# A change to a kernel

A Trainium2 kernel in raw Bass. Each change is traced through the code before it is run; then its result is given, and at the end why.

## The inputs

The reference program's inputs, by name, type and shape:

~~~text
L0_attn_x: float32 [8, 512, 128]
L0_attn_Wq: float32 [128, 128]
L0_attn_Wk: float32 [128, 128]
L0_attn_Wv: float32 [128, 128]
L0_ffn_gate_w: float32 [32, 128]
L0_ffn_e_bias: float32 [32]
L0_ffn_up_w: float32 [32, 64, 128]
L0_ffn_down_w: float32 [32, 128, 64]
L0_ffn_shared_up_w: float32 [256, 128]
L0_ffn_shared_down_w: float32 [128, 256]
~~~

## The kernel

This version passes the check below. Parts that the changes do not touch are left out, as marked.

~~~python
from contextlib import ExitStack
import concourse.bass as bass
import numpy as np
from concourse import mybir
F32 = mybir.dt.float32
F32R = mybir.dt.float32r
ALU = mybir.AluOpType
ACT = mybir.ActivationFunctionType
AXX = mybir.AxisListType.X
P = 128
B, T, D = 8, 512, 128
TT = T // P
NT = B * TT
H, HD = 16, 8
QUAD = 4
NQ = H // QUAD
NE, EI = 32, 64
SI = 256
NG, GE = 8, 4
TOPG, TOPK = 4, 6
ROUTED_SCALE = 2.5
SLICES = NE * EI // P
EPS = P // EI
NSH = SI // P
PARTS = 3
VW = 32
LOW, MARK = -3.0e38, 3.0e38
EPS_LN = 1e-5
TWO_ONES = np.array([0x3F803F80], np.uint32).view(np.float32)[0]
UNITS = B * SLICES
STEPS = B * NQ
COPIES = 4
ROWS = COPIES * HD
SC_ROWS = ROWS + 1
ST_ROWS = ROWS + 3
SIDE = 64
TILES = TT * QUAD
GATES = 4
RING = 2
RELUS = 4
STORES = 8
LOADS = 4
MAXES = 2
LAG = 2
AHEAD = 12
FIRST_AHEAD = 8
SC_HEAD = (1, 0, 3, 2)
SC_AT = {}
def place_scores():
    at = TILES + FIRST_AHEAD
    for u in range(UNITS):
        due = min(TILES * (u // TT + 1) + AHEAD + (u % TT + 1) * QUAD, TILES * STEPS)
        left = max(0, due - at)
        if u < TT:
            left = min(left, QUAD + 1)
        for h in range(QUAD):
            n = -(-left // (QUAD - h))
            SC_AT[u, h] = list(range(at, at + n))
            at += n
            left -= n
    assert at == TILES * STEPS
place_scores()
def build(nc, x, wqT, wkT, wvT, gateT, e_bias, upT, down, shared_upT, shared_down, rope, ident_d,
          expert_rows, head_rows, out):
    ctx = ExitStack()
    with ctx:
        def sb(name, shape, dt=F32):
            return ctx.enter_context(nc.sbuf_tensor(name, shape, dt))
        def sem(name):
            return ctx.enter_context(nc.semaphore(name))
        q_dram = nc.dram_tensor("q_stack", (H, COPIES, HD, B * T), F32).ap()
        k_dram = nc.dram_tensor("k_stack", (H, COPIES, HD, B * T), F32).ap()
        gate_dram = nc.dram_tensor("gate_rows", (B * NE, T), F32).ap()
# ... lines 74 to 79 left out
        ident = sb("ident", [P, P])
        gate_at = sb("gate_at", [P, RING, GATES, T])
        x_in = gate_at[:].rearrange("p r g t -> p (r g t)").rearrange("p (n d) -> p n d", d=D)
        stats = sb("stats", [P, NT, 6]); mv = sb("mv", [P, NT, 2])
        ln = sb("ln", [P, 4, NT])
        qk32 = sb("qk32", [P, 2, B * T])
        stacks = sb("stacks", [P, NQ, 2, 2, T], F32R)
        qk_parts = sb("qk_parts", [P, 2, 2, T], F32R)
        x_res = sb("x_res", [P, TT, D])
        v_aug = sb("v_aug", [P, 2, TT, H, VW])
        probs = sb("probs", [P, 2, QUAD, T])
        xn = probs[:].rearrange("p a h t -> p (a h t)").rearrange("p (t d) -> p t d", d=D)
        relu = sb("relu", [P, RELUS, T])
# ... lines 93 to 95 left out
        gates = sb("gates", [P, TT, NE])
        gT = sb("gT", [NE, T])
        att_sb = sb("att_sb", [P, T])
        rec = sb("rec", [P, TT * QUAD])
        att_y = sb("att_y", [P, TT, NQ, QUAD * HD])
        y = sb("y", [P, 2, T])
        nmax = sb("nmax", [P, 2, TILES])
        n_parts = sb("n_parts", [P, 2, 2, 2 * TT], F32R)
        m_parts = sb("m_parts", [2 * TILES, P], F32R)
        sig = sb("sig", [P, NT, NE])
        sc = sb("sc", [P, TT, NE]); tmp = sb("tmp", [P, TT, NE])
        pair = sb("pair", [P, 6, TT, NG])
        gsc = sb("gsc", [P, TT, NG + TOPG]); gtop = sb("gtop", [P, TT, 8])
        gmark = sb("gmark", [P, TT, NG + TOPG])
        msk = sb("msk", [P, TT, NE + 2]); etop = sb("etop", [P, TT, 8]); emark = sb("emark", [P, TT, NE + 2])
        wsum = sb("wsum", [P, 2, TT])
        bank = [ctx.enter_context(nc.psum_tensor(n, [P, 512], F32))
                for n in ("sc0", "sc1", "st0", "st1", "pv", "upb", "tr", "acc")]
        qk_b = (bank[4], bank[7])
        sc_b, st_b, pv_b, up_b, tr_b, acc_b = bank[0:2], bank[2:4], bank[4], bank[5], bank[6], bank[7]
        x_ld = [sem(f"x_ld{i}") for i in range(B)]
        id_ld = sem("id_ld"); w_ld = sem("w_ld"); w2_ld = sem("w2_ld"); x_res_ld = sem("x_res_ld")
        st_ld = [sem(f"st_ld{j}") for j in range(NQ)]
        m_ld = [sem(f"m_ld{j}") for j in range(NQ)]
        gate_ld = [sem(f"gate_ld{i}") for i in range(RING)]
        stored = sem("stored"); gate_stored = sem("gate_stored"); y_stored = sem("y_stored")
        set_ready = sem("set_ready")
        link = sem("link"); var_ready = sem("var_ready"); std_ready = sem("std_ready"); inv_ready = sem("inv_ready")
        xn_ready = sem("xn_ready"); xn_pool = sem("xn_pool"); xnT_psum = sem("xnT_psum"); xnT_ready = sem("xnT_ready")
        lg_psum = sem("lg_psum"); lgT_ready = sem("lgT_ready"); logit_ready = sem("logit_ready"); sig_ready = sem("sig_ready")
        route_step = sem("route_step"); gates_ready = sem("gates_ready"); gT_ready = sem("gT_ready")
        proj_ready = sem("proj_ready"); qk32_ready = sem("qk32_ready")
        hi_ready = sem("hi_ready"); lo_ready = sem("lo_ready")
        s_done = sem("s_done"); s_read = sem("s_read")
        n_hi = sem("n_hi"); n_lo = sem("n_lo"); m_turned = sem("m_turned"); m_ready = sem("m_ready")
        t_done = sem("t_done"); probs_ready = sem("probs_ready")
        pv_done = sem("pv_done"); att_ready = sem("att_ready"); att_turned = sem("att_turned")
        rec_ready = sem("rec_ready"); atty_ready = sem("atty_ready")
        v_done = sem("v_done"); v_ready = sem("v_ready")
        gate_turned = sem("gate_turned")
        up_done = sem("up_done"); relu_ready = sem("relu_ready")
        gated_ready = sem("gated_ready"); g_ready = sem("g_ready")
        sh_done = sem("sh_done"); sh_relu = sem("sh_relu"); sh_ready = sem("sh_ready")
        down_done = sem("down_done"); shdown_done = sem("shdown_done")
        sum_ready = sem("sum_ready"); y_ready = sem("y_ready")
        V_UNIT, SH_UNIT, GATE_UNIT = 3, (7, 11), 12
        MAX_KT, ATT_KT = 1, 2
        CUT_SLOT = 0
        SHDOWN_UNIT = (4, 5)
        SQUARE_UNIT = (8, 13)
        SPLIT_UNIT = (5, 6, 7, 8)
        SUM_UNIT, Y_UNIT = 2, 4
        DVE_LN, POOL_LN = (0, 1, 2), (3, 4, 5, 6, 7)
        LN_GROUPS = (slice(0, TT), slice(TT, NT // 2), slice(NT // 2, NT))
        LOGITS = ((0,), (1, 2, 3), (4, 5, 6, 7))
        NW1 = 5
        ROUTE_AT = (0, 2, 5, 7, 9, 11, 13, 15, 18, 20)
        ROUTE_PIECES, ROUTE_STEPS = len(ROUTE_AT) - 1, ROUTE_AT[-1]
        PRELUDE = [("warm", 32), ("x", 0), ("warm", 6), ("q", 0), ("k", 0), ("logits", 0), ("warm", 36), ("x", 1),
                   ("warm", 6), ("q", 1), ("k", 1), ("x", 2), ("x", 3), ("q", 2), ("k", 2), ("warm", 20),
                   ("std", 2), ("sig", 0)]
        BESIDE = [("q", 3), ("k", 3), ("logits", 1), ("x", 4), ("logits_out", 1), ("q", 4), ("k", 4), ("v", 0),
                  ("x", 5), ("shared", 0), ("q", 5), ("shared", 1), ("k", 5), ("gate", 0)]
        BEHIND = [("x", 6), ("q", 6), ("k", 6), ("x", 7), ("logits", 2), ("q", 7), ("k", 7), ("logits_out", 2)]
        ROUTE_FROM = 2
        Q_COPIES, K_COPIES = ((0, 1), (2, 3)), ((0, 2), (1, 3))
        def head_at(i):
            h = SC_HEAD[i % QUAD]
            return h % 2, h // 2, i // QUAD
        def turn_b(i):
            return up_b if i in (0, 2) else tr_b
        def max_column(i):
            side, pr, qt = head_at(i)
            return side * (2 * TT) + pr * TT + qt
        def wait(eng, semaphore, count):
            if count > 0:
                eng.wait_ge(semaphore, count)
        block = ctx.enter_context(nc.Block())
        @block.sync
        def _(sp):
            def load_x(i):
                sp.dma_start(x_in[:, i * TT:(i + 1) * TT, :],
                             x[i * T:(i + 1) * T, :].rearrange("(t p) d -> p t d", p=P)).then_inc(x_ld[i], 16)
            def store_parts(b):
                t_at = slice(b * T, (b + 1) * T)
                for w, dram, copies in ((0, q_dram, Q_COPIES), (1, k_dram, K_COPIES))[:2 if b else 1]:
                    for part, ready in ((0, hi_ready), (1, lo_ready)):
                        sp.wait_ge(ready, b * 2 + w + 1)
                        for c in copies[part]:
                            sp.dma_start(dram[:, c, :, t_at], qk_parts[:, w, part, :].bitcast(F32)
                                         ).then_inc(stored, 16)
            def load_stack(b, j):
                t_at = slice(b * T, (b + 1) * T)
                sp.wait_ge(stored, (b + 1) * (STORES * 16))
                for w, dram in ((0, q_dram), (1, k_dram)):
                    rows = dram[j * QUAD:(j + 1) * QUAD, :, :, t_at].rearrange("(r e) c d t -> e (c d) r t", e=2)
                    for e in range(2):
                        sp.dma_start(stacks[e * SIDE:e * SIDE + ROWS, j, w, :, :].bitcast(F32), rows[e]
                                     ).then_inc(st_ld[j], 16)
            def load_max(s):
                sp.wait_ge(m_ready, s + 1)
                for e in range(2):
                    row = e * SIDE + SC_ROWS
                    sp.dma_start(stacks[row:row + 2, s % NQ, 0, :, :].rearrange("o r (q t) -> o (r q) t", t=P)
                                 .bitcast(F32), m_parts[e * TILES:(e + 1) * TILES, :].bitcast(F32)
                                 ).then_inc(m_ld[s % NQ], 16)
            def store_gates(b):
                sp.wait_ge(gT_ready, b + 1)
                sp.dma_start(gate_dram[b * NE:(b + 1) * NE, :], gT[:]).then_inc(gate_stored, 16)
            def load_gates(group):
                b, j = group // NQ, group % NQ
                if j == 0:
                    sp.wait_ge(gate_stored, (b + 1) * 16)
                wait(sp, g_ready, (group - RING + 1) * GATES)
                for e in range(EPS):
                    sp.dma_start(gate_at[e * EI:(e + 1) * EI, group % RING, :, :],
                                 gate_dram[b * NE:(b + 1) * NE, :].rearrange("(j n e) t -> j e n t", n=GATES, e=EPS)[j, e]
                                 .partition_broadcast(EI)).then_inc(gate_ld[group % RING], 16)
            def load_residual(b):
                wait(sp, sum_ready, b)
                sp.dma_start(x_res[:], x[b * T:(b + 1) * T, :].rearrange("(t p) d -> p t d", p=P)
                             ).then_inc(x_res_ld, 16)
            def store_y(b):
                sp.wait_ge(y_ready, b + 1)
                sp.dma_start(out[b * T:(b + 1) * T, :].rearrange("(t p) d -> p t d", p=P),
                             y[:, 1, :].rearrange("p (t d) -> p t d", d=D)).then_inc(y_stored, 16)
# ... lines 222 to 246 left out
            for s in range(STEPS):
# ... lines 248 to 258 left out
                if b + 1 < B:
                    sp.wait_ge(t_done, (s + 1) * TILES)
                    load_stack(b + 1, j)
            store_y(B - 1)
            sp.wait_ge(y_stored, B * 16)
        @block.gpsimd
        def _(pool):
            def set_rows(quads):
                for e in range(2):
                    at = slice(e * SIDE + ROWS, (e + 1) * SIDE)
                    for w in range(2):
                        last = nc.gpsimd.memset(stacks[at, quads, w].bitcast(F32), float(w))
                last.then_inc(set_ready, 1)
            def set_v(i, count):
                nc.gpsimd.memset(v_aug[:, i], 0.0).then_inc(set_ready, 1)
                pool.wait_ge(set_ready, count)
                nc.gpsimd.memset(v_aug[:, i, :, :, HD:HD + 1], 1.0).then_inc(set_ready, 1)
            def split(b, k):
                w, part = k // 2, k % 2
                src = qk32[:, w, b * T:(b + 1) * T]
                if part == 0:
                    pool.wait_ge(qk32_ready, (b - 1) * 2 + w + 1)
                    pool.wait_ge(stored, b * (STORES * 16))
                    nc.gpsimd.tensor_copy(qk_parts[:, w, 0, :], src).then_inc(hi_ready, 1)
                else:
                    pool.wait_ge(hi_ready, b * 2 + w + 1)
                    nc.gpsimd.tensor_tensor(qk_parts[:, w, 1, :], src, qk_parts[:, w, 0, :].bitcast(F32),
                                            ALU.subtract).then_inc(lo_ready, 1)
            def square(b, i):
                pool.wait_ge(sh_relu, b * NSH + i + 1)
                nc.gpsimd.tensor_tensor(sh[:, i, :], sh[:, i, :], sh[:, i, :], ALU.mult).then_inc(sh_ready, 1)
            def gating(u):
                group = u // GATES
                pool.wait_ge(relu_ready, u + 1)
                if u % GATES == 0:
                    pool.wait_ge(gate_ld[group % RING], (group // RING + 1) * (EPS * 16))
                nc.gpsimd.tensor_tensor(gated[:, u % 2, :], gate_at[:, group % RING, u % GATES, :],
                                        relu[:, u % RELUS, :], ALU.mult).then_inc(gated_ready, 1)
                wait(pool, down_done, u - 1)
                pool.wait_ge(gated_ready, u + 1)
                nc.gpsimd.tensor_tensor(g[:, u % 2, :], gated[:, u % 2, :], relu[:, u % RELUS, :],
                                        ALU.mult).then_inc(g_ready, 1)
            def finish(b):
                pool.wait_ge(sum_ready, b + 1)
                pool.wait_ge(atty_ready, (b + 1) * NQ)
                wait(pool, y_stored, b * 16)
                nc.gpsimd.tensor_tensor(y[:, 1, :], y[:, 0, :], att_y[:].rearrange("p t j c -> p (t j c)"),
                                        ALU.add).then_inc(y_ready, 1)
            set_rows(slice(0, 2))
            pool.wait_ge(set_ready, 1)
            pool.wait_ge(xn_ready, 1)
            set_v(0, 2)
            for i in POOL_LN:
                pool.wait_ge(inv_ready, 1 if i < B // 2 else 2)
                for t in range(i * TT, (i + 1) * TT):
                    last = nc.gpsimd.tensor_scalar(xn[:, t, :], x_in[:, t, :], mv[:, t, 0:1], ln[:, 1, t:t + 1],
                                                   ALU.subtract, ALU.mult)
                last.then_inc(xn_pool, 1)
            pool.wait_ge(xn_pool, len(POOL_LN))
            set_rows(slice(2, 4))
            pool.wait_ge(set_ready, 4)
            for k in range(4):
                split(1, k)
            set_v(1, 5)
            for i in range(NSH):
                square(0, i)
            for u in range(UNITS):
                b, n = u // SLICES, u % SLICES
                gating(u)
                if n in SPLIT_UNIT and b + 2 < B:
# ... lines 329 to 335 left out
        def _(act):
            def std(i):
                act.wait_ge(var_ready, i + 1)
                nc.scalar.activation(ln[:, 1, LN_GROUPS[i]], ln[:, 0, LN_GROUPS[i]], ACT.Sqrt).then_inc(std_ready, 1)
            def rotate(i, w):
                act.wait_ge(proj_ready, i * 2 + w + 1)
                scale = fac[:, i * 2 + w:i * 2 + w + 1]
                if i == 0:
                    nc.scalar.activation(qk_parts[:, w, 0, :], qk_b[w][:], ACT.Copy, scale=scale
                                         ).then_inc(hi_ready, 1)
                else:
                    nc.scalar.activation(qk32[:, w, i * T:(i + 1) * T], qk_b[w][:], ACT.Copy, scale=scale
                                         ).then_inc(qk32_ready, 1)
            def store_first_k(part):
                act.wait_ge((hi_ready, lo_ready)[part], 2)
                for c in K_COPIES[part]:
                    act.dma_start(k_dram[:, c, :, 0:T], qk_parts[:, 1, part, :].bitcast(F32)).then_inc(stored, 16)
            def router_scores(i):
                act.wait_ge(logit_ready, i + 1)
                batches = LOGITS[i]
                tiles = slice(batches[0] * TT, (batches[-1] + 1) * TT)
                n = len(batches)
                nc.scalar.activation(sig[:, tiles, :].rearrange("p (b t) e -> p t b e", t=TT),
                                     st_b[i > 0][:, 0:TT * n * NE].rearrange("p (t b e) -> p t b e", t=TT, b=n),
                                     ACT.Sigmoid).then_inc(sig_ready, 1)
            def logits_evac(i):
                act.wait_ge(lg_psum, i)
                rows = len(LOGITS[i]) * NE
                nc.scalar.activation(gated[0:rows, i - 1, :], st_b[0][0:rows, :], ACT.Copy).then_inc(lgT_ready, 1)
            def v_out(b):
                act.wait_ge(v_done, b + 1)
                if b < 2:
                    act.wait_ge(set_ready, (3, 6)[b])
                wait(act, pv_done, (b - 1) * SLICES)
                src = (tr_b if b else up_b)[:]
                nc.scalar.activation(v_aug[:, b % 2, :, :, 0:HD],
                                     src.rearrange("p (t h d) -> p t h d", t=TT, h=H),
                                     ACT.Copy).then_inc(v_ready, 1)
            def shared_relu(b, i):
                act.wait_ge(sh_done, b * NSH + i + 1)
                wait(act, shdown_done, (b - 1) * NSH + i + 1)
                nc.scalar.activation(sh[:, i, :], (tr_b if b else up_b)[:], ACT.Relu).then_inc(sh_relu, 1)
            def max_rows(s):
                act.wait_ge(m_turned, s + 1)
                if s:
                    act.wait_ge(m_ld[(s - 1) % NQ], ((s - 1) // NQ + 1) * (MAXES * 16))
                nc.scalar.activation(m_parts[:], tr_b[0:2 * TILES, 0:P], ACT.Copy).then_inc(m_ready, 1)
            def gate_out(b):
                act.wait_ge(gate_turned, b + 1)
                wait(act, gate_stored, b * 16)
                nc.scalar.activation(gT[:, :], tr_b[0:NE, :], ACT.Copy).then_inc(gT_ready, 1)
            def exponent(u, h):
                act.wait_ge(t_done, u * QUAD + h + 1)
                if h == 0:
                    wait(act, pv_done, u - 1)
                nc.scalar.activation(probs[:, u % 2, h, :], st_b[h % 2][:], ACT.Exp).then_inc(probs_ready, 1)
            def relu_out(u):
                act.wait_ge(up_done, u + 1)
                wait(act, g_ready, u - RELUS + 1)
                nc.scalar.activation(relu[:, u % RELUS, :], up_b[:], ACT.Relu).then_inc(relu_ready, 1)
            def att_evac(q):
                act.wait_ge(pv_done, (q + 1) * TT)
                wait(act, att_turned, q)
                nc.scalar.activation(att_sb[:], pv_b[:], ACT.Copy).then_inc(att_ready, 1)
            std(0)
            act.wait_ge(w_ld, NW1 * 16)
            for kind, i in PRELUDE + BESIDE + [("max", 0)] + BEHIND:
                if kind == "x":
# ... lines 404 to 424 left out
                elif kind == "v":
                    v_out(0)
                elif kind == "shared":
                    shared_relu(0, i)
            for u in range(UNITS):
                b, n, kt, q = u // SLICES, u % SLICES, u % TT, u // TT
                exponent(u, 0)
                exponent(u, 1)
                if u:
                    relu_out(u - 1)
                exponent(u, 2)
                exponent(u, 3)
                if kt == 0 and q:
                    att_evac(q - 1)
                if kt == MAX_KT and q + 1 < STEPS:
                    max_rows(q + 1)
                if b + 1 < B:
                    if n == V_UNIT:
# ... lines 443 to 450 left out
        def _(dve):
            done = [0]
            def then(ins):
                done[0] += 1
                ins.then_inc(link, 1)
                dve.wait_ge(link, done[0])
            def stats_of(tiles):
                for t in range(tiles.start, tiles.stop):
                    if t % TT == 0:
                        dve.wait_ge(x_ld[t // TT], 16)
                    last = nc.vector.bn_stats(stats[:, t, :], x_in[:, t, :])
                then(last)
                for t in range(tiles.start, tiles.stop):
                    last = nc.vector.bn_aggr(mv[:, t, :], stats[:, t, :])
                then(last)
                nc.vector.tensor_scalar_add(ln[:, 0, tiles], mv[:, tiles, 1], EPS_LN).then_inc(var_ready, 1)
            def invert(i):
                tiles = LN_GROUPS[i]
                dve.wait_ge(std_ready, i + 1)
                l4 = [ln[:, k, tiles] for k in range(4)]
                then(nc.vector.reciprocal(l4[2], l4[1]))
                then(nc.vector.tensor_tensor(l4[3], l4[0], l4[2], ALU.mult))
                then(nc.vector.tensor_tensor(l4[2], l4[3], l4[1], ALU.add))
                then(nc.vector.tensor_scalar(l4[3], l4[2], 0.5, None, ALU.mult))
                return nc.vector.reciprocal(l4[1], l4[3])
            def normalise(i):
                for t in range(i * TT, (i + 1) * TT):
                    last = nc.vector.tensor_scalar(xn[:, t, :], x_in[:, t, :], mv[:, t, 0:1], ln[:, 1, t:t + 1],
                                                   ALU.subtract, ALU.mult)
                last.then_inc(xn_ready, 1)
            def first_low(w):
                dve.wait_ge(hi_ready, w + 1)
                nc.vector.scalar_tensor_tensor(qk_parts[:, w, 1, :], qk_b[w][:], fac[:, w:w + 1],
                                               qk_parts[:, w, 0, :].bitcast(F32), ALU.mult, ALU.subtract
                                               ).then_inc(lo_ready, 1)
            def route(b, piece):
                count = [ROUTE_AT[piece]]
                def then(ins):
                    count[0] += 1
                    ins.then_inc(route_step, 1)
                    dve.wait_ge(route_step, b * ROUTE_STEPS + count[0])
# ... lines 492 to 538 left out
                elif piece == 8:
                    then(nc.vector.reciprocal(wsum[:, 0, :], wsum[:, 1, :]))
                    then(nc.vector.tensor_scalar(wsum[:, 1, :], wsum[:, 0, :], ROUTED_SCALE, None, ALU.mult))
                    wait(dve, gate_turned, b)
                    nc.vector.tensor_tensor(gates[:], tmp[:],
                                            wsum[:, 1, :].unsqueeze(2).to_broadcast([P, TT, NE]), ALU.mult
                                            ).then_inc(gates_ready, 1)
                assert count[0] == ROUTE_AT[piece + 1]
            def row_max(tile):
                s, i = tile // TILES, tile % TILES
                dve.wait_ge(s_done, tile + 1)
                if i == 0:
                    wait(dve, n_lo, s - 1)
                at = max_column(i)
                nc.vector.tensor_reduce(out=nmax[:, s % 2, at:at + 1], in_=sc_b[i % 2][:],
                                        op=ALU.max, axis=AXX, negate=True).then_inc(s_read, 1)
            def cut_max(s):
                dve.wait_ge(s_read, (s + 1) * TILES)
                wait(dve, m_turned, s)
                src = nmax[:, s % 2, :].rearrange("p (e c) -> p e c", e=2)
                nc.vector.tensor_copy(n_parts[:, :, 0, :], src).then_inc(n_hi, 1)
                dve.wait_ge(n_hi, s + 1)
                nc.vector.tensor_tensor(n_parts[:, :, 1, :], src, n_parts[:, :, 0, :].bitcast(F32), ALU.subtract
                                        ).then_inc(n_lo, 1)
            def att_out(q):
                j = q % NQ
                dve.wait_ge(att_turned, q + 1)
                if j == 0:
                    wait(dve, y_ready, q // NQ)
                a4 = tr_b[:].rearrange("p (n c) -> p n c", c=VW)
                nc.vector.reciprocal(rec[:].unsqueeze(2), a4[:, :, HD:HD + 1]).then_inc(rec_ready, 1)
                dve.wait_ge(rec_ready, q + 1)
                nc.vector.tensor_tensor(att_y[:, :, j, :].rearrange("p t (h d) -> p t h d", d=HD),
                                        a4[:, :, 0:HD].rearrange("p (t h) d -> p t h d", h=QUAD),
                                        rec[:].rearrange("p (t h) -> p t h", h=QUAD).unsqueeze(3)
                                        .to_broadcast([P, TT, QUAD, HD]), ALU.mult).then_inc(atty_ready, 1)
            def add_residual(b):
                dve.wait_ge(x_res_ld, (b + 1) * 16)
                dve.wait_ge(down_done, (b + 1) * SLICES)
                wait(dve, y_ready, b)
                nc.vector.tensor_tensor(y[:, 0, :], acc_b[:], x_res[:].rearrange("p t d -> p (t d)"),
                                        ALU.add).then_inc(sum_ready, 1)
            nc.vector.memset(gsc[:, :, NG:], LOW)
            nc.vector.memset(msk[:, :, NE:], LOW)
            stats_of(LN_GROUPS[0])
            then(invert(0))
            normalise(0)
            stats_of(LN_GROUPS[1])
            first_low(0)
            first_low(1)
            then(invert(1))
# ... lines 590 to 619 left out
        def _(pe):
            def transpose_x(i):
                if i in DVE_LN:
                    pe.wait_ge(xn_ready, DVE_LN.index(i) + 1)
                else:
                    pe.wait_ge(xn_pool, POOL_LN.index(i) + 1)
                if i >= 2:
                    pe.wait_ge(xnT_ready, i - 1 if i < 4 else i)
                if i == 6:
                    pe.wait_ge(m_ready, 1)
                for t in range(TT):
                    last = nc.tensor.transpose(turn_b(i)[:, t * P:(t + 1) * P], xn[:, i * TT + t, :], ident[:])
                last.then_inc(xnT_psum, 1)
            def project(i, w):
                pe.wait_ge(xnT_ready, i + 1)
                if i == 1:
                    pe.wait_ge(lo_ready, w + 1)
                elif i:
                    pe.wait_ge(qk32_ready, (i - 2) * 2 + w + 1)
                nc.tensor.matmul(qk_b[w][:], (wq, wk)[w][:], xnT[:, i * T:(i + 1) * T],
                                 start=True, stop=True).then_inc(proj_ready, 1)
            def warm(n):
                for _ in range(n):
                    nc.tensor.transpose(sc_b[0][:, 0:P], ident[:], ident[:])
# ... lines 644 to 659 left out
            def logits_transpose(i):
                pe.wait_ge(lgT_ready, i)
                if i > 1:
                    pe.wait_ge(sig_ready, i)
                rows = len(LOGITS[i]) * NE
                for t in range(TT):
                    m = nc.tensor.transpose(st_b[1][:, t * rows:(t + 1) * rows], gated[0:rows, i - 1, t * P:(t + 1) * P],
                                            ident[0:rows, 0:rows])
                m.then_inc(logit_ready, 1)
            def make_v(b):
                for t in range(TT):
                    m = nc.tensor.matmul((tr_b if b else up_b)[:, t * P:(t + 1) * P],
                                         xnT[:, b * T + t * P:b * T + (t + 1) * P], wv[:], start=True, stop=True)
                m.then_inc(v_done, 1)
            def shared_up(b, i):
                nc.tensor.matmul((tr_b if b else up_b)[:], sup[:, i * P:(i + 1) * P], xnT[:, b * T:(b + 1) * T],
                                 start=True, stop=True).then_inc(sh_done, 1)
            def gate_transpose(b):
                pe.wait_ge(gates_ready, b + 1)
                for t in range(TT):
                    m = nc.tensor.transpose(tr_b[0:NE, t * P:(t + 1) * P], gates[:, t, :], ident[:])
                m.then_inc(gate_turned, 1)
            def max_transpose(s):
                pe.wait_ge(n_lo, s + 1)
                nc.tensor.transpose(tr_b[0:2 * TILES, 0:P],
                                    n_parts[:].rearrange("p e k c -> p (e k c)").bitcast(F32), ident[:]
                                    ).then_inc(m_turned, 1)
            def att_transpose(q):
                pe.wait_ge(att_ready, q + 1)
                for t in range(TT):
                    m = nc.tensor.transpose(tr_b[:, t * P:(t + 1) * P], att_sb[:, t * P:(t + 1) * P], ident[:])
                m.then_inc(att_turned, 1)
            def score(tile):
                s, i = tile // TILES, tile % TILES
                side, pr, qt = head_at(i)
                rows = slice(side * SIDE, side * SIDE + SC_ROWS)
                if i == 0:
                    pe.wait_ge(st_ld[s % NQ], (s // NQ + 1) * (LOADS * 16))
                    if s in (0, 2):
                        pe.wait_ge(set_ready, (1, 4)[s // 2])
                wait(pe, s_read, tile - 1)
                nc.tensor.matmul(sc_b[i % 2][:], stacks[rows, s % NQ, 0, pr, qt * P:(qt + 1) * P],
                                 stacks[rows, s % NQ, 1, pr, :], start=True, stop=True).then_inc(s_done, 1)
            def weights_product(u, h):
                j, kt = u // TT % NQ, u % TT
                side, pr = h % 2, h // 2
                rows = slice(side * SIDE, side * SIDE + ST_ROWS)
                if kt == 0 and h == 0:
                    pe.wait_ge(m_ld[j], (u // SLICES + 1) * (MAXES * 16))
                wait(pe, probs_ready, u * QUAD + h - 1)
                nc.tensor.matmul(st_b[h % 2][:], stacks[rows, j, 1, pr, kt * P:(kt + 1) * P],
                                 stacks[rows, j, 0, pr, :], start=True, stop=True).then_inc(t_done, 1)
            def pv(u):
                b, j, kt = u // SLICES, u // TT % NQ, u % TT
                if u % SLICES == 0:
                    pe.wait_ge(v_ready, b + 1)
                pe.wait_ge(probs_ready, (u + 1) * QUAD)
                if kt == 0:
                    wait(pe, att_ready, u // TT)
                for h in range(QUAD):
                    m = nc.tensor.matmul(pv_b[h * VW:(h + 1) * VW, :], v_aug[:, b % 2, kt, j * QUAD + h, :],
                                         probs[:, u % 2, h, :], start=kt == 0, stop=kt == TT - 1)
                m.then_inc(pv_done, 1)
            def down_slice(src, weights, first, end):
                for t in range(TT):
                    m = nc.tensor.matmul(acc_b[:, t * P:(t + 1) * P], src[:, t * P:(t + 1) * P], weights,
                                         start=first and t == 0, stop=end, skip_group_check=True)
                return m
            def expert_down(u):
                b, n = u // SLICES, u % SLICES
                pe.wait_ge(g_ready, u + 1)
                if n == 0:
                    wait(pe, sum_ready, b)
                down_slice(g[:, u % 2, :], dn[:, n, :], n == 0, n == SLICES - 1).then_inc(down_done, 1)
            def shared_down(b, i):
                pe.wait_ge(sh_ready, b * NSH + i + 1)
                down_slice(sh[:, i, :], sdn[:, i, :], False, False).then_inc(shdown_done, 1)
            def expert_up(u):
                b, n = u // SLICES, u % SLICES
                wait(pe, relu_ready, u)
                nc.tensor.matmul(up_b[:], up[:, n * P:(n + 1) * P], xnT[:, b * T:(b + 1) * T],
                                 start=True, stop=True).then_inc(up_done, 1)
            def prelude(kind, i):
                if kind == "x":
# ... lines 744 to 781 left out
            pe.wait_ge(qk32_ready, 2 * (B - 1))
            pe.wait_ge(sig_ready, len(LOGITS))
            pe.wait_ge(w2_ld, 5 * 16)
            pe.wait_ge(sh_relu, NSH)
            for u in range(UNITS):
                b, n, kt, q = u // SLICES, u % SLICES, u % TT, u // TT
                for h in range(QUAD):
                    weights_product(u, h)
                    for tile in SC_AT[u, h]:
                        score(tile)
                    if h == 1 and u:
                        pv(u - 1)
                if kt == MAX_KT and q + 1 < STEPS:
                    if q == 0:
                        pe.wait_ge(m_ready, 1)
                    elif n == 1 or b + 1 == B:
                        wait(pe, atty_ready, q - 1)
                    elif n == 5:
                        pe.wait_ge(v_ready, b + 2)
# ... lines 801 to 805 left out
                if kt == ATT_KT and q:
                    if q < STEPS - 1:
                        pe.wait_ge(m_ready, q + 2)
                    else:
                        pe.wait_ge(atty_ready, q - 1)
                    att_transpose(q - 1)
                if b + 1 < B:
                    if n == V_UNIT:
                        wait(pe, atty_ready, q)
                        if b == 0:
                            pe.wait_ge(m_ready, 2)
                        make_v(b + 1)
                    if n in SH_UNIT:
                        pe.wait_ge(atty_ready, q)
                        shared_up(b + 1, SH_UNIT.index(n))
                    if n == GATE_UNIT:
                        pe.wait_ge(sh_relu, (b + 2) * NSH)
                        gate_transpose(b + 1)
                if n in SHDOWN_UNIT:
                    shared_down(b, SHDOWN_UNIT.index(n))
                if u >= LAG:
                    expert_down(u - LAG)
                expert_up(u)
            pv(UNITS - 1)
            for u in range(UNITS - LAG, UNITS):
                expert_down(u)
            pe.wait_ge(atty_ready, STEPS - 1)
            att_transpose(STEPS - 1)
def kernel(L0_attn_x, L0_attn_Wq, L0_attn_Wk, L0_attn_Wv, L0_ffn_gate_w, L0_ffn_e_bias, L0_ffn_up_w,
           L0_ffn_down_w, L0_ffn_shared_up_w, L0_ffn_shared_down_w):
    from concourse import bacc
    from concourse.bass_utils import run_bass_kernel_spmd
    half = HD // 2
    theta = 1.0 / 10000.0 ** (np.arange(0, HD, 2, dtype=np.float64) / HD)
    angle = np.arange(B, dtype=np.float64)[:, None] * theta[None, :]
    turn = np.concatenate([np.cos(angle) + np.sin(angle), np.cos(angle) - np.sin(angle)], axis=1)
    assert turn.shape == (B, 2 * half)
    rope = np.tile(np.stack([turn / np.sqrt(HD), turn], axis=1).reshape(2 * B, HD).T, (H, 1)).astype(np.float32)
    def lay(a):
        return np.ascontiguousarray(a)
    x = np.asarray(L0_attn_x)
    arrays = {
        "x": lay(x.reshape(B * T, D)),
        "wqT": lay(np.asarray(L0_attn_Wq).T),
        "wkT": lay(np.asarray(L0_attn_Wk).T),
        "wvT": lay(np.asarray(L0_attn_Wv).T),
        "gateT": lay(np.asarray(L0_ffn_gate_w).T),
        "e_bias": lay(np.asarray(L0_ffn_e_bias)),
        "upT": lay(np.asarray(L0_ffn_up_w).reshape(NE * EI, D).T),
        "down": lay(np.asarray(L0_ffn_down_w).transpose(0, 2, 1).reshape(NE * EI, D)),
        "shared_upT": lay(np.asarray(L0_ffn_shared_up_w).T),
        "shared_down": lay(np.asarray(L0_ffn_shared_down_w).T),
        "rope": lay(rope),
        "ident_d": np.eye(P, dtype=np.float32),
        "expert_rows": np.tile(np.eye(NE, dtype=np.float32), (PARTS, 1)),
        "head_rows": np.repeat(np.tile(np.eye(QUAD, dtype=np.float32), (PARTS, 1)), T // 2, axis=1) * TWO_ONES,
    }
    nc = bacc.Bacc("TRN2", target_bir_lowering=False, num_devices=1)
    args = [nc.dram_tensor(f"in_{n}", a.shape, mybir.dt.from_np(a.dtype), kind="ExternalInput").ap()
            for n, a in arrays.items()]
    out = nc.dram_tensor("out", (B * T, D), F32, kind="ExternalOutput").ap()
    build(nc, *args, out)
    r = run_bass_kernel_spmd(nc, [{f"in_{n}": a for n, a in arrays.items()}], core_ids=[0])
    return r.results[0]["out"].reshape(B, T, D)
~~~

## The check

Each version is built for the chip and then run in the instruction-level simulator with its race detector on. The run must end, and the outputs must be finite and agree with the reference within bounds. A version can fail by a data race, a semaphore race, a deadlock, NaN or inf, wrong values, a read of memory that it has not written, or a refusal by the build. The simulator fills memory that was never written with NaN and refuses most reads of bytes that still belong to an earlier tile.

## Change 1, to the kernel above

~~~diff
--- before.py
+++ after.py
@@ -4,6 +4,7 @@
 from concourse import mybir
 F32 = mybir.dt.float32
 F32R = mybir.dt.float32r
+BF16 = mybir.dt.bfloat16
 ALU = mybir.AluOpType
 ACT = mybir.ActivationFunctionType
 AXX = mybir.AxisListType.X
@@ -31,20 +32,18 @@
 STEPS = B * NQ
 COPIES = 4
 ROWS = COPIES * HD
-SC_ROWS = ROWS + 1
-ST_ROWS = ROWS + 3
-SIDE = 64
+MAX_PARTS = 3
 TILES = TT * QUAD
 GATES = 4
 RING = 2
 RELUS = 4
 STORES = 8
-LOADS = 4
-MAXES = 2
+LOADS = 2
+MAXES = MAX_PARTS
 LAG = 2
 AHEAD = 12
 FIRST_AHEAD = 8
-SC_HEAD = (1, 0, 3, 2)
+SC_HEAD = (2, 3, 0, 1)
 SC_AT = {}
 def place_scores():
     at = TILES + FIRST_AHEAD
@@ -83,7 +82,7 @@
         stats = sb("stats", [P, NT, 6]); mv = sb("mv", [P, NT, 2])
         ln = sb("ln", [P, 4, NT])
         qk32 = sb("qk32", [P, 2, B * T])
-        stacks = sb("stacks", [P, NQ, 2, 2, T], F32R)
+        stacks = sb("stacks", [P, NQ, 2, T], F32R)
         qk_parts = sb("qk_parts", [P, 2, 2, T], F32R)
         x_res = sb("x_res", [P, TT, D])
         v_aug = sb("v_aug", [P, 2, TT, H, VW])
@@ -99,9 +98,11 @@
         rec = sb("rec", [P, TT * QUAD])
         att_y = sb("att_y", [P, TT, NQ, QUAD * HD])
         y = sb("y", [P, 2, T])
-        nmax = sb("nmax", [P, 2, TILES])
-        n_parts = sb("n_parts", [P, 2, 2, 2 * TT], F32R)
-        m_parts = sb("m_parts", [2 * TILES, P], F32R)
+        nmax = sb("nmax", [P, 2, TILES]); n_rest = sb("n_rest", [P, TILES])
+        n_parts = sb("n_parts", [P, MAX_PARTS, TILES], BF16)
+        m_parts = sb("m_parts", [MAX_PARTS * TILES, P], BF16)
+        m_rows = sb("m_rows", [P, 2, T], BF16)
+        ones = sb("ones", [P, P], BF16); ident_b = sb("ident_b", [P, P], BF16)
         sig = sb("sig", [P, NT, NE])
         sc = sb("sc", [P, TT, NE]); tmp = sb("tmp", [P, TT, NE])
         pair = sb("pair", [P, 6, TT, NG])
@@ -127,7 +128,8 @@
         proj_ready = sem("proj_ready"); qk32_ready = sem("qk32_ready")
         hi_ready = sem("hi_ready"); lo_ready = sem("lo_ready")
         s_done = sem("s_done"); s_read = sem("s_read")
-        n_hi = sem("n_hi"); n_lo = sem("n_lo"); m_turned = sem("m_turned"); m_ready = sem("m_ready")
+        n_step = sem("n_step"); n_cut = sem("n_cut"); ident_ready = sem("ident_ready"); ones_ready = sem("ones_ready")
+        m_turned = sem("m_turned"); m_ready = sem("m_ready")
         t_done = sem("t_done"); probs_ready = sem("probs_ready")
         pv_done = sem("pv_done"); att_ready = sem("att_ready"); att_turned = sem("att_turned")
         rec_ready = sem("rec_ready"); atty_ready = sem("atty_ready")
@@ -160,13 +162,16 @@
         ROUTE_FROM = 2
         Q_COPIES, K_COPIES = ((0, 1), (2, 3)), ((0, 2), (1, 3))
         def head_at(i):
-            h = SC_HEAD[i % QUAD]
-            return h % 2, h // 2, i // QUAD
+            return SC_HEAD[i % QUAD], i // QUAD
+        def rows_of(h):
+            return slice(h * ROWS, (h + 1) * ROWS)
+        def max_rows_of(h):
+            return slice(h * ROWS, h * ROWS + MAX_PARTS)
         def turn_b(i):
             return up_b if i in (0, 2) else tr_b
         def max_column(i):
-            side, pr, qt = head_at(i)
-            return side * (2 * TT) + pr * TT + qt
+            h, qt = head_at(i)
+            return h * TT + qt
         def wait(eng, semaphore, count):
             if count > 0:
                 eng.wait_ge(semaphore, count)
@@ -188,17 +193,15 @@
                 t_at = slice(b * T, (b + 1) * T)
                 sp.wait_ge(stored, (b + 1) * (STORES * 16))
                 for w, dram in ((0, q_dram), (1, k_dram)):
-                    rows = dram[j * QUAD:(j + 1) * QUAD, :, :, t_at].rearrange("(r e) c d t -> e (c d) r t", e=2)
-                    for e in range(2):
-                        sp.dma_start(stacks[e * SIDE:e * SIDE + ROWS, j, w, :, :].bitcast(F32), rows[e]
-                                     ).then_inc(st_ld[j], 16)
+                    sp.dma_start(stacks[:, j, w, :].bitcast(F32),
+                                 dram[j * QUAD:(j + 1) * QUAD, :, :, t_at].rearrange("h c d t -> (h c d) t")
+                                 ).then_inc(st_ld[j], 16)
             def load_max(s):
                 sp.wait_ge(m_ready, s + 1)
-                for e in range(2):
-                    row = e * SIDE + SC_ROWS
-                    sp.dma_start(stacks[row:row + 2, s % NQ, 0, :, :].rearrange("o r (q t) -> o (r q) t", t=P)
-                                 .bitcast(F32), m_parts[e * TILES:(e + 1) * TILES, :].bitcast(F32)
-                                 ).then_inc(m_ld[s % NQ], 16)
+                wait(sp, t_done, (s - 1) * TILES)
+                for k in range(MAX_PARTS):
+                    sp.dma_start(m_rows[k::ROWS, s % 2, :].rearrange("h (q t) -> h q t", t=P),
+                                 m_parts[k * TILES:(k + 1) * TILES, :]).then_inc(m_ld[s % NQ], 16)
             def store_gates(b):
                 sp.wait_ge(gT_ready, b + 1)
                 sp.dma_start(gate_dram[b * NE:(b + 1) * NE, :], gT[:]).then_inc(gate_stored, 16)
@@ -263,12 +266,6 @@
             sp.wait_ge(y_stored, B * 16)
         @block.gpsimd
         def _(pool):
-            def set_rows(quads):
-                for e in range(2):
-                    at = slice(e * SIDE + ROWS, (e + 1) * SIDE)
-                    for w in range(2):
-                        last = nc.gpsimd.memset(stacks[at, quads, w].bitcast(F32), float(w))
-                last.then_inc(set_ready, 1)
             def set_v(i, count):
                 nc.gpsimd.memset(v_aug[:, i], 0.0).then_inc(set_ready, 1)
                 pool.wait_ge(set_ready, count)
@@ -304,10 +301,9 @@
                 wait(pool, y_stored, b * 16)
                 nc.gpsimd.tensor_tensor(y[:, 1, :], y[:, 0, :], att_y[:].rearrange("p t j c -> p (t j c)"),
                                         ALU.add).then_inc(y_ready, 1)
-            set_rows(slice(0, 2))
-            pool.wait_ge(set_ready, 1)
+            nc.gpsimd.memset(ones[:], 1.0).then_inc(ones_ready, 1)
             pool.wait_ge(xn_ready, 1)
-            set_v(0, 2)
+            set_v(0, 1)
             for i in POOL_LN:
                 pool.wait_ge(inv_ready, 1 if i < B // 2 else 2)
                 for t in range(i * TT, (i + 1) * TT):
@@ -315,11 +311,9 @@
                                                    ALU.subtract, ALU.mult)
                 last.then_inc(xn_pool, 1)
             pool.wait_ge(xn_pool, len(POOL_LN))
-            set_rows(slice(2, 4))
-            pool.wait_ge(set_ready, 4)
             for k in range(4):
                 split(1, k)
-            set_v(1, 5)
+            set_v(1, 3)
             for i in range(NSH):
                 square(0, i)
             for u in range(UNITS):
@@ -365,7 +359,7 @@
             def v_out(b):
                 act.wait_ge(v_done, b + 1)
                 if b < 2:
-                    act.wait_ge(set_ready, (3, 6)[b])
+                    act.wait_ge(set_ready, (2, 4)[b])
                 wait(act, pv_done, (b - 1) * SLICES)
                 src = (tr_b if b else up_b)[:]
                 nc.scalar.activation(v_aug[:, b % 2, :, :, 0:HD],
@@ -379,7 +373,7 @@
                 act.wait_ge(m_turned, s + 1)
                 if s:
                     act.wait_ge(m_ld[(s - 1) % NQ], ((s - 1) // NQ + 1) * (MAXES * 16))
-                nc.scalar.activation(m_parts[:], tr_b[0:2 * TILES, 0:P], ACT.Copy).then_inc(m_ready, 1)
+                nc.scalar.activation(m_parts[:], tr_b[0:MAX_PARTS * TILES, 0:P], ACT.Copy).then_inc(m_ready, 1)
             def gate_out(b):
                 act.wait_ge(gate_turned, b + 1)
                 wait(act, gate_stored, b * 16)
@@ -428,12 +422,10 @@
                     shared_relu(0, i)
             for u in range(UNITS):
                 b, n, kt, q = u // SLICES, u % SLICES, u % TT, u // TT
-                exponent(u, 0)
-                exponent(u, 1)
                 if u:
                     relu_out(u - 1)
-                exponent(u, 2)
-                exponent(u, 3)
+                for h in range(QUAD):
+                    exponent(u, h)
                 if kt == 0 and q:
                     att_evac(q - 1)
                 if kt == MAX_KT and q + 1 < STEPS:
@@ -548,18 +540,22 @@
                 s, i = tile // TILES, tile % TILES
                 dve.wait_ge(s_done, tile + 1)
                 if i == 0:
-                    wait(dve, n_lo, s - 1)
+                    wait(dve, n_cut, s - 1)
                 at = max_column(i)
                 nc.vector.tensor_reduce(out=nmax[:, s % 2, at:at + 1], in_=sc_b[i % 2][:],
                                         op=ALU.max, axis=AXX, negate=True).then_inc(s_read, 1)
             def cut_max(s):
                 dve.wait_ge(s_read, (s + 1) * TILES)
                 wait(dve, m_turned, s)
-                src = nmax[:, s % 2, :].rearrange("p (e c) -> p e c", e=2)
-                nc.vector.tensor_copy(n_parts[:, :, 0, :], src).then_inc(n_hi, 1)
-                dve.wait_ge(n_hi, s + 1)
-                nc.vector.tensor_tensor(n_parts[:, :, 1, :], src, n_parts[:, :, 0, :].bitcast(F32), ALU.subtract
-                                        ).then_inc(n_lo, 1)
+                src = nmax[:, s % 2, :]
+                nc.vector.tensor_copy(n_parts[:, 0, :], src).then_inc(n_step, 1)
+                dve.wait_ge(n_step, s * MAX_PARTS + 1)
+                nc.vector.tensor_tensor(n_rest[:], src, n_parts[:, 0, :], ALU.subtract).then_inc(n_step, 1)
+                dve.wait_ge(n_step, s * MAX_PARTS + 2)
+                nc.vector.tensor_copy(n_parts[:, 1, :], n_rest[:]).then_inc(n_step, 1)
+                dve.wait_ge(n_step, s * MAX_PARTS + 3)
+                nc.vector.tensor_tensor(n_parts[:, 2, :], n_rest[:], n_parts[:, 1, :], ALU.subtract
+                                        ).then_inc(n_cut, 1)
             def att_out(q):
                 j = q % NQ
                 dve.wait_ge(att_turned, q + 1)
@@ -580,6 +576,8 @@
                                         ALU.add).then_inc(sum_ready, 1)
             nc.vector.memset(gsc[:, :, NG:], LOW)
             nc.vector.memset(msk[:, :, NE:], LOW)
+            dve.wait_ge(id_ld, 16)
+            nc.vector.tensor_copy(ident_b[:], ident[:]).then_inc(ident_ready, 1)
             stats_of(LN_GROUPS[0])
             then(invert(0))
             normalise(0)
@@ -680,10 +678,11 @@
                     m = nc.tensor.transpose(tr_b[0:NE, t * P:(t + 1) * P], gates[:, t, :], ident[:])
                 m.then_inc(gate_turned, 1)
             def max_transpose(s):
-                pe.wait_ge(n_lo, s + 1)
-                nc.tensor.transpose(tr_b[0:2 * TILES, 0:P],
-                                    n_parts[:].rearrange("p e k c -> p (e k c)").bitcast(F32), ident[:]
-                                    ).then_inc(m_turned, 1)
+                if s == 0:
+                    pe.wait_ge(ident_ready, 1)
+                pe.wait_ge(n_cut, s + 1)
+                nc.tensor.matmul(tr_b[0:MAX_PARTS * TILES, 0:P], n_parts[:].rearrange("p k c -> p (k c)"),
+                                 ident_b[:], start=True, stop=True).then_inc(m_turned, 1)
             def att_transpose(q):
                 pe.wait_ge(att_ready, q + 1)
                 for t in range(TT):
@@ -691,24 +690,25 @@
                 m.then_inc(att_turned, 1)
             def score(tile):
                 s, i = tile // TILES, tile % TILES
-                side, pr, qt = head_at(i)
-                rows = slice(side * SIDE, side * SIDE + SC_ROWS)
+                h, qt = head_at(i)
                 if i == 0:
                     pe.wait_ge(st_ld[s % NQ], (s // NQ + 1) * (LOADS * 16))
-                    if s in (0, 2):
-                        pe.wait_ge(set_ready, (1, 4)[s // 2])
                 wait(pe, s_read, tile - 1)
-                nc.tensor.matmul(sc_b[i % 2][:], stacks[rows, s % NQ, 0, pr, qt * P:(qt + 1) * P],
-                                 stacks[rows, s % NQ, 1, pr, :], start=True, stop=True).then_inc(s_done, 1)
+                nc.tensor.matmul(sc_b[i % 2][:], stacks[rows_of(h), s % NQ, 0, qt * P:(qt + 1) * P],
+                                 stacks[rows_of(h), s % NQ, 1, :], start=True, stop=True).then_inc(s_done, 1)
+            def weights_max(u, h):
+                j, kt = u // TT % NQ, u % TT
+                if kt == 0 and h == 0:
+                    pe.wait_ge(m_ld[j], (u // SLICES + 1) * (MAXES * 16))
+                if u == 0 and h == 0:
+                    pe.wait_ge(ones_ready, 1)
+                wait(pe, probs_ready, u * QUAD + h - 1)
+                nc.tensor.matmul(st_b[h % 2][:], ones[max_rows_of(h), :], m_rows[max_rows_of(h), u // TT % 2, :],
+                                 start=True, stop=False)
             def weights_product(u, h):
                 j, kt = u // TT % NQ, u % TT
-                side, pr = h % 2, h // 2
-                rows = slice(side * SIDE, side * SIDE + ST_ROWS)
-                if kt == 0 and h == 0:
-                    pe.wait_ge(m_ld[j], (u // SLICES + 1) * (MAXES * 16))
-                wait(pe, probs_ready, u * QUAD + h - 1)
-                nc.tensor.matmul(st_b[h % 2][:], stacks[rows, j, 1, pr, kt * P:(kt + 1) * P],
-                                 stacks[rows, j, 0, pr, :], start=True, stop=True).then_inc(t_done, 1)
+                nc.tensor.matmul(st_b[h % 2][:], stacks[rows_of(h), j, 1, kt * P:(kt + 1) * P],
+                                 stacks[rows_of(h), j, 0, :], start=False, stop=True).then_inc(t_done, 1)
             def pv(u):
                 b, j, kt = u // SLICES, u // TT % NQ, u % TT
                 if u % SLICES == 0:
@@ -720,17 +720,21 @@
                     m = nc.tensor.matmul(pv_b[h * VW:(h + 1) * VW, :], v_aug[:, b % 2, kt, j * QUAD + h, :],
                                          probs[:, u % 2, h, :], start=kt == 0, stop=kt == TT - 1)
                 m.then_inc(pv_done, 1)
-            def down_slice(src, weights, first, end):
-                for t in range(TT):
+            def down_slice(src, weights, first, end, tiles=range(TT)):
+                for t in tiles:
                     m = nc.tensor.matmul(acc_b[:, t * P:(t + 1) * P], src[:, t * P:(t + 1) * P], weights,
                                          start=first and t == 0, stop=end, skip_group_check=True)
                 return m
-            def expert_down(u):
+            def expert_down(u, half):
                 b, n = u // SLICES, u % SLICES
-                pe.wait_ge(g_ready, u + 1)
-                if n == 0:
-                    wait(pe, sum_ready, b)
-                down_slice(g[:, u % 2, :], dn[:, n, :], n == 0, n == SLICES - 1).then_inc(down_done, 1)
+                if half == 0:
+                    pe.wait_ge(g_ready, u + 1)
+                    if n == 0:
+                        wait(pe, sum_ready, b)
+                last = down_slice(g[:, u % 2, :], dn[:, n, :], n == 0, n == SLICES - 1,
+                                  range(half * TT // 2, (half + 1) * TT // 2))
+                if half:
+                    last.then_inc(down_done, 1)
             def shared_down(b, i):
                 pe.wait_ge(sh_ready, b * NSH + i + 1)
                 down_slice(sh[:, i, :], sdn[:, i, :], False, False).then_inc(shdown_done, 1)
@@ -785,12 +789,18 @@
             pe.wait_ge(sh_relu, NSH)
             for u in range(UNITS):
                 b, n, kt, q = u // SLICES, u % SLICES, u % TT, u // TT
-                for h in range(QUAD):
+                for h in range(0, QUAD, 2):
+                    weights_max(u, h)
+                    weights_max(u, h + 1)
                     weights_product(u, h)
-                    for tile in SC_AT[u, h]:
+                    weights_product(u, h + 1)
+                    for tile in SC_AT[u, h] + SC_AT[u, h + 1]:
                         score(tile)
-                    if h == 1 and u:
-                        pv(u - 1)
+                    if h == 0:
+                        if u:
+                            pv(u - 1)
+                        if u >= LAG:
+                            expert_down(u - LAG, 0)
                 if kt == MAX_KT and q + 1 < STEPS:
                     if q == 0:
                         pe.wait_ge(m_ready, 1)
@@ -824,11 +834,12 @@
                 if n in SHDOWN_UNIT:
                     shared_down(b, SHDOWN_UNIT.index(n))
                 if u >= LAG:
-                    expert_down(u - LAG)
+                    expert_down(u - LAG, 1)
                 expert_up(u)
             pv(UNITS - 1)
             for u in range(UNITS - LAG, UNITS):
-                expert_down(u)
+                expert_down(u, 0)
+                expert_down(u, 1)
             pe.wait_ge(atty_ready, STEPS - 1)
             att_transpose(STEPS - 1)
 def kernel(L0_attn_x, L0_attn_Wq, L0_attn_Wk, L0_attn_Wv, L0_ffn_gate_w, L0_ffn_e_bias, L0_ffn_up_w,
~~~

### Trace

1. The diff, in order.
- BF16 is added. SIDE, SC_ROWS and ST_ROWS go. LOADS is 2, MAXES is 3, SC_HEAD is (2,3,0,1).
- `stacks` becomes [P, NQ, 2, T]. `n_rest`, bf16 `n_parts`, `m_parts`, `m_rows`, `ones` and `ident_b` are new or reshaped.
- `n_hi`/`n_lo` become `n_step`/`n_cut`; `ident_ready` and `ones_ready` are new.
- `load_stack` issues 2 DMAs. `load_max` issues 3 into `m_rows`, with a `t_done` wait.
- Pool drops `set_rows` and renumbers `set_ready`.
- ACT copies 48 rows in `max_rows` and moves `relu_out` ahead of the exponents.
- DVE cuts the maximum in three and makes `ident_b`.
- PE: `max_transpose` is a matmul, scores use 32 rows, `weights_max` opens the `st_b` group, `expert_down` is halved, and the unit loop is regrouped.

2. Stack layout. `rearrange("h c d t -> (h c d) t")` gives 4*4*8 = 128 partitions; c has stride 8 rows of d and h has 32, so the merge is regular. Head h lies on h*32..h*32+31, matching `rows_of(h)`. Q copies are hi,hi,lo,lo and K copies hi,lo,hi,lo, so 32 rows still sum all four products. `st_ld[j]` gains 32 per batch, and score waits `(s // NQ + 1) * (LOADS * 16)` = 32, 64, ..., 256. The ones row formerly inside the stack is no longer read, so dropping `set_rows` leaves nothing unwritten.

3. Does a row tile at partition 96 break a rule? The Trainium skill's TensorE page allows row starts 0/32/64/96 for a small K. K=32 and K=3 both fit one strip. `pv_b[h * VW:...]` already uses column start 96, though the row side is new. By that rule it is legal.

4. Maximum columns. `head_at(i)` gives h = SC_HEAD[i%4] and qt = i//4; the column is h*4+qt, so i=0 goes to 8, i=1 to 12, i=2 to 0, and i=15 to 7. All 16 are distinct. `n_parts` flattens to k*16+c, and multiplying its transpose by `ident_b` puts row k*16+h*4+qt in `tr_b`. `m_rows[k::ROWS, s % 2, :]` is partitions k, k+32, k+64, k+96, viewed [4,4,128], filled from 16 rows in (h,q) order. The destination steps partitions only in dim 0. The source has 2 dims against 3, as the former [2,8,128] against [16,128] did, with 2048 elements on each side.

5. Precision. hi = bf16(n), rest = n - hi, then bf16(rest), then the remainder: three 8-bit significands cover fp32. The ones product adds -max[q] to column q on every k partition, which is the required sign and axis. Each bf16 value survives the fp32 PSUM and the Copy to bf16 exactly.

6. DVE chain. `n_step` rises three times per cut and is waited at 3s+1, 3s+2, 3s+3; `n_cut` rises once. Can the next cut overwrite `n_rest` under its last reader? `wait(dve, m_turned, s)` follows a PE matmul that waited `n_cut` s, which closes that and `n_parts` too. `row_max` at s waits `n_cut` s-1, so slot s%2 has been read.

7. `m_rows` slots. Slot s%2 was read by step s-2. `wait(sp, t_done, (s - 1) * TILES)` covers all 16 products of that step, and each is issued behind its `weights_max` on PE, whose matmuls complete in program order. For s=2 the count is 16. Readers wait `m_ld[j]` at 48 per batch, a full total over three DMAs. ACT waits for the same total before rewriting `m_parts`. `load_max(s+1)` needs `t_done` 16s, which PE has passed when its maximum is turned at kt=1 of step s.

8. Set-up. `set_v(0, 1)` takes `set_ready` to 1, then 2; `set_v(1, 3)` takes it to 3, then 4; `v_out` waits (2, 4). `ones` is guarded at u=0. `ident_b` needs `id_ld` 16; the load is in the omitted SP lines. SBUF use falls, since `stacks` shrinks by 16 KiB and the additions take about 3 KiB.

9. Accumulation. For h=0,1 PE issues max0, max1, product0, product1 into banks st0, st1, st0, st1. `start=True` clears its own bank only; the later `start=False` product adds. Both writers of a bank use the same row strip, so the different-row-tile hazard in the Trainium skill's PSUM page does not arise. Reuse for h=2 waits `probs_ready` 4u+1 and for h=3 waits 4u+2: exactly exponents (u,0) and (u,1). Score banks remain guarded by `s_read`.

10. `tr_b` now uses rows 32-47 as well. At n=5 `v_ready` is waited, and steps at n=1 wait `atty_ready`; n=9 and n=13 lie in omitted lines, but rows 0-31 needed protection from the full-width readers already.

11. ACT order. `relu_out(u-1)` needs `up_done` u, issued at the end of PE iteration u-1. Exponent(u,0) needs a product issued later still. The swap therefore asks for nothing newer. At u=17, `expert_up(16)` needs relu 15, done at ACT unit 16. No cycle.

12. Halved down product. Only t=0 of n=0 has start, clearing `acc_b`'s bits; t=1..3 then overwrite, even with scores between the halves. `shared_down` falls after half 0 and before half 1 at n=4,5, with start False, which only adds. `down_done` rises after the second half, so `g` slots stay safe. At u=2 half 0 needs g 0, and gating(0) needs no down.

13. The moved `sum_ready` wait. At u=18, `expert_down(16, 0)` waits `sum_ready` 1 before the (18,2) and (18,3) scores; formerly it came after them. `place_scores` gives due 104 against 100, so each h has one tile there. Could DVE require those tiles before `add_residual(0)`? `add_residual` needs `down_done` 16, posted at the end of PE iteration 17, so it can run early in unit 18. Whether DVE runs it before its unit-18 reductions is in omitted DVE lines. The printed lines show no cycle; this remains the main uncertainty.

14. Weighing. Layout, counts, slots and accumulation close. The riskiest new access is `weights_max` reading `m_rows`, closed by the 48-per-batch `m_ld` wait and the `t_done` wait in `load_max`. A hang through the earlier `sum_ready` wait is possible but unsupported by a printed line. The forecast is a pass.

Verdict before the run: it passes the check (chance of passing: 66 in 100).

### Result

The version passed the check. It also gave the right result on a Trainium2 chip.

## Why change 1 passed

A near version failed with a data race:

~~~text
PsumBankConflict: PSUM bank conflict (core 0): PE WRITE(st0) and the earlier PE WRITE(st0) both use PSUM bank 2, partitions 0-31, and nothing orders them: the earlier instruction is PE instruction #210 and engine PE is only synchronized with PE instructions through #207. PSUM collision: two Tensor Engine matmuls from different row tiles (stationary operands at SBUF partitions 0 and 64, tiling mode 32x128) write the same PSUM bank quadrant (partitions 0-127 and 0-127) without ordering. The PE array runs different row tiles of one tiling mode concurrently; on trn2 this is NRT error 1004 (PSUM_COLLISION) at 4 or more fp32 columns per matmul and silently wrong sums at 1-2 columns.
[cut]
~~~

From that version to this one (the hunks that bear on the fault; 4 others are left out):

~~~diff
--- before.py
+++ after.py
@@ -167,10 +167,10 @@
             return slice(h * ROWS, (h + 1) * ROWS)
         def max_rows_of(h):
-            return slice(h % 2 * ROWS, h % 2 * ROWS + MAX_PARTS)
+            return slice(h * ROWS, h * ROWS + MAX_PARTS)
         def turn_b(i):
             return up_b if i in (0, 2) else tr_b
         def max_column(i):
             h, qt = head_at(i)
-            return h % 2 * (2 * TT) + h // 2 * TT + qt
+            return h * TT + qt
         def wait(eng, semaphore, count):
             if count > 0:
@@ -200,8 +200,7 @@
                 sp.wait_ge(m_ready, s + 1)
                 wait(sp, t_done, (s - 1) * TILES)
-                for e in range(2):
-                    at = e * MAX_PARTS * 2 * TT
-                    sp.dma_start(m_rows[max_rows_of(e), s % 2, :, :].rearrange("o r (q t) -> o (r q) t", t=P),
-                                 m_parts[at:at + MAX_PARTS * 2 * TT, :]).then_inc(m_ld[s % NQ], 16)
+                for k in range(MAX_PARTS):
+                    sp.dma_start(m_rows[k::ROWS, s % 2, :].rearrange("h (q t) -> h q t", t=P),
+                                 m_parts[k * TILES:(k + 1) * TILES, :]).then_inc(m_ld[s % NQ], 16)
             def store_gates(b):
                 sp.wait_ge(gT_ready, b + 1)
@@ -705,5 +704,5 @@
                     pe.wait_ge(ones_ready, 1)
                 wait(pe, probs_ready, u * QUAD + h - 1)
-                nc.tensor.matmul(st_b[h % 2][:], ones[max_rows_of(h), :], m_rows[max_rows_of(h), u // TT % 2, h // 2, :],
+                nc.tensor.matmul(st_b[h % 2][:], ones[max_rows_of(h), :], m_rows[max_rows_of(h), u // TT % 2, :],
                                  start=True, stop=False)
             def weights_product(u, h):
~~~

The riskiest place is the new two-matmul group in each `st_b` bank. `weights_max(u, h)` opens it and `weights_product(u, h)` adds to it with no wait between them that orders the two, so both must use one row tile. `return slice(h * ROWS, h * ROWS + MAX_PARTS)` ensures this: its start equals that of `rows_of(h)`, namely 0, 32, 64 or 96.

The near version used `slice(h % 2 * ROWS, h % 2 * ROWS + MAX_PARTS)`. For h=2 the maximum matmul reads from partition 0 while the product reads from partition 64, both writing `st0`. The message names exactly those starts and that bank, with PE instruction #210 as the earlier write. The pair is likely `weights_max` and `weights_product` of h=2. For h=3 the starts would be 32 and 96, on `st1`.

The change therefore spreads the three parts to `m_rows[k::ROWS, s % 2, :]`, so each head finds its maximum in its own strip. Reuse of a bank by another strip, h=0 then h=2, is separated by `wait(pe, probs_ready, u * QUAD + h - 1)`.

The rule is in the message and in the Trainium skill's PSUM page: different row tiles may not write one bank quadrant at the same time.

The trace in hindsight. The forecast was right. Step 9 decided it: same strip within a group, and `probs_ready` 4u+1 or 4u+2 before the bank passes to another strip.
Step 10 is false in "steps at n=1 wait `atty_ready`": at u=1, where q is 0, the code takes `pe.wait_ge(m_ready, 1)`. Its "At n=5 `v_ready` is waited" also fails in the last batch, where `elif n == 1 or b + 1 == B` is taken first and `atty_ready` is waited.
Step 11 is false in "At u=17, `expert_up(16)`": that call ends iteration u=16. Its `relu_ready` 16 comes from ACT unit 16, so the no-cycle finding stands.
Steps 8, 10 and 13 leaned on left-out lines: the `id_ld` load, the `tr_b` waits at n=9 and n=13, and the place of `add_residual`. The pass settles those doubts for the simulator, and the chip run gave the right result. The hang feared in step 13 is not in this version.

To carry over. When one matmul is split into an accumulation pair with small K, compare the start partitions of both stationary operands for every head. Two row tiles of one tiling mode writing one PSUM bank quadrant need a wait or an explicit drain between them, even though both run on TensorE.
